# A change to a kernel

A Trainium2 kernel in Tile for eight cores. Each change is traced through the code before it is run; then its result is given, and at the end why.

## The inputs

From the reference program:

~~~python
kernel_name = 'mk_macaron_d1_jaxref_r4_a535d3'
~~~

The reference program's inputs, by name, type and shape, before any split over the cores:

~~~text
L0_attn_x: bfloat16 [1, 4096, 256]
L0_attn_WQ: bfloat16 [16, 16, 256]
L0_attn_WK: bfloat16 [16, 16, 256]
L0_attn_WV: bfloat16 [16, 16, 256]
L0_attn_WO: bfloat16 [16, 256, 16]
L0_ffn_W_exp: bfloat16 [256, 1024]
L0_ffn_b_exp: bfloat16 [1024]
L0_ffn_up_weights: bfloat16 [10, 512, 2, 2]
L0_ffn_up_bias: bfloat16 [1024]
L0_ffn_down_weights: bfloat16 [10, 512, 2, 2]
L0_ffn_W_con: bfloat16 [1024, 256]
L0_ffn_b_con: bfloat16 [256]
L0_ffn_down_bias: bfloat16 [256]
~~~

## The kernel

This version passes the check below.

~~~python
import numpy as np
import ml_dtypes
from concourse import mybir
import concourse.bass as bass
BF = mybir.dt.bfloat16
F32 = mybir.dt.float32
AF = mybir.ActivationFunctionType
ALU = mybir.AluOpType
SAFE = 57600.0
GROUP = [list(range(8))]
ALL8 = ("core_a", "core_b", "hbm")
EPS = 1e-5
def input_shard_spec():
    return {
        "L0_ffn_W_exp": (None, ALL8),
        "L0_ffn_b_exp": (ALL8,),
        "L0_ffn_up_bias": (ALL8,),
    }
def _bf(a):
    return np.ascontiguousarray(a).astype(ml_dtypes.bfloat16)
def _tables():
    p = np.arange(64)
    i = np.arange(128)
    rep = np.zeros((64, 14, 128), np.float32)
    for k in range(7):
        for ik in range(2):
            rep[:, 2 * k + ik, :] = ((p[:, None] >> k) == (i[None, :] >> (k + 1))) & (((i[None, :] >> k) & 1) == ik)
    msk = np.zeros((64, 128), np.float32)
    off = 0
    for k in range(7):
        s = 1 << k
        msk[:, off:off + s] = (p[:, None] & (s - 1)) == np.arange(s)[None, :]
        off += s
    fold = np.concatenate([rep.reshape(64, -1), msk], axis=1)
    ident = np.eye(128, dtype=np.float32)
    hmask = ((i[:, None] // 16) == np.arange(8)[None, :]).astype(np.float32)
    gen = np.concatenate([ident, hmask], axis=1)
    r = np.arange(128)
    causal = np.zeros((8, 128, 16), np.float32)
    sel = np.zeros((8, 128, 8), np.float32)
    for c in range(8):
        causal[c] = r[:, None] <= (16 * c + np.arange(16))[None, :]
        sel[c, :, c] = 1.0
    core = np.concatenate([causal, sel], axis=2)
    e16 = np.zeros((16, 8, 128), np.float32)
    for b in range(8):
        e16[b, b, :] = 1.0
        e16[8 + b, b, :] = 1.0
    past = np.zeros((8, 128, 8, 128), np.float32)
    p8, u16 = r // 16, r % 16
    for c in range(8):
        for t in range(8):
            past[c, :, t, :] = np.where((t < p8)[:, None] | ((t == p8)[:, None] & (r[None, :] <= (16 * c + u16)[:, None])), 0.0, -1e30)
    return _bf(fold), _bf(gen), _bf(core), _bf(e16.reshape(16, 1024)), _bf(past.reshape(8, 128, 1024))
def _zero_fill(eng, ap):
    eng.memset(ap, 0.0)
def kernel(tc, ins, outs):
    nc = tc.nc
    v, s, g, pe = nc.vector, nc.scalar, nc.gpsimd, nc.tensor
    ET = mybir.EngineType
    x = ins["L0_attn_x"]
    out = outs[0]
    t_fold, t_gen, t_core, t_e16, t_past = _tables()
    d_past = nc.inline_tensor(t_past, name="c_past")
    d_fold = nc.inline_tensor(t_fold, name="c_fold")
    d_gen = nc.inline_tensor(t_gen, name="c_gen")
    d_core = nc.inline_tensor(t_core, name="c_core")
    d_e16 = nc.inline_tensor(t_e16, name="c_esel")
    pid = nc.partition_id()
    with (
        tc.sbuf_pool(name="w", bufs=1) as wp,
        tc.sbuf_pool(name="a", bufs=2) as ap,
        tc.psum_pool(name="ps", bufs=2) as pp,
    ):
        def big():
            return pp.tile([128, 1536], F32, name="psS", tag="S", bufs=2)
        def misc(dt=F32, tag="m"):
            return pp.tile([128, 512 if dt == F32 else 1024], dt, name="psM", tag=tag, bufs=1)
        def bcast(dst, src, pat="R p f -> S p R f", **kw):
            return (dst, src, pat, kw)
        def gather(*items):
            with tc.collective(replica_groups=GROUP, shared_outs=[d[:] for d, _, _, _ in items], sems=len(items)) as cc:
                incs = [cc.remote_dma_broadcast_einops(d[:], sr, remote_sem=r, repeat=pat, **kw)
                        for r, (d, sr, pat, kw) in zip(cc.sems, items)]
                for r, inc, (d, _, _, _) in zip(cc.sems, incs, items):
                    cc.wait_inc(r, inc, acquire=[d[:]])
        wlo = wp.tile([64, 2, 7, 4], BF, name="wlo")
        for ud, nm in enumerate(("up", "down")):
            srcv = ins[f"L0_ffn_{nm}_weights"][0:7].rearrange("k (c p) a b -> c p k (a b)", c=8)
            nc.sync.dma_start(out=wlo[:, ud, :, :], in_=srcv[bass.ds(pid, 1)].rearrange("o p k e -> (o p) k e"))
        fold = wp.tile([64, 15 * 128], BF, name="fold", tag="r3")
        s.dma_start(out=fold[:], in_=d_fold[:, :])
        gen = wp.tile([128, 136], BF, name="gen")
        g.dma_start(out=gen[:], in_=d_gen[:, :])
        ident = gen[:, 0:128]
        hmask = gen[:, 128:136]
        wexp = wp.tile([128, 2, 128], BF, name="wexp")
        s.dma_start(out=wexp[:], in_=ins["L0_ffn_W_exp"][:, :].rearrange("(h p) i -> p h i", p=128))
        wexpT = wp.tile([128, 258], BF, name="wexpT")
        g.dma_start(out=wexpT[:, 256:257], in_=ins["L0_ffn_b_exp"][:].unsqueeze(1))
        whi = wp.tile([128, 2, 12, 4], BF, name="whi")
        for ud, nm in enumerate(("up", "down")):
            srcv = ins[f"L0_ffn_{nm}_weights"][7:10].rearrange("k (n p) a b -> p (k n) (a b)", p=128)
            g.dma_start(out=whi[:, ud, :, :], in_=srcv)
        core = wp.tile([128, 24], BF, name="core")
        nc.sync.dma_start(out=core[:], in_=d_core[bass.ds(pid, 1)].rearrange("o p f -> (o p) f"))
        causal = core[:, 0:16]
        sel = core[:, 16:24]
        xt = wp.tile([128, 4, 256], BF, name="xt")
        xv = x[0].rearrange("(i t c u) d -> i t c u d", i=4, t=8, c=8, u=16)
        for i in range(4):
            nc.sync.dma_start(out=xt[:, i, :], in_=xv[i, :, bass.ds(pid, 1), :, :])
        wcon = wp.tile([128, 8, 256], BF, name="wcon", tag="r0")
        g.dma_start(out=wcon[:], in_=ins["L0_ffn_W_con"][:, :].rearrange("(b p) n -> p b n", p=128))
        ub = wp.tile([128, 1], BF, name="ub")
        g.dma_start(out=ub[:], in_=ins["L0_ffn_up_bias"][:].unsqueeze(1))
        wqkv = wp.tile([128, 3, 2, 256], BF, name="wqkv", tag="r4")
        for j, nm in enumerate(("WQ", "WK", "WV")):
            nc.sync.dma_start(out=wqkv[:, j, :, :], in_=ins[f"L0_attn_{nm}"].rearrange("h k d -> (h k) d").rearrange("(m p) d -> p m d", p=128))
        brow = wp.tile([128, 256], BF, name="brow")
        v.memset(brow[:], 0.0)
        nc.sync.dma_start(out=brow[0:1, :], in_=ins["L0_ffn_b_con"][:].unsqueeze(0))
        nc.sync.dma_start(out=brow[1:2, :], in_=ins["L0_ffn_down_bias"][:].unsqueeze(0))
        esel = wp.tile([128, 1024], BF, name="esel")
        v.memset(esel[:], 0.0)
        nc.sync.dma_start(out=esel[0:16, :], in_=d_e16[:, :])
        wup = wp.tile([128, 8, 260], BF, name="wup")
        wdn = wp.tile([128, 8, 256], BF, name="wdn")
        bias16 = wp.tile([128, 128], BF, name="bias16")
        ones = wp.tile([128, 128], BF, name="ones")
        sq = [wp.tile([128, 4, 128], BF, name=f"sq{i}") for i in range(4)]
        nm = wp.tile([8, 4, 4], F32, name="nm")
        flag = wp.tile([128, 1], mybir.dt.int32, name="flag")
        expo = wp.tile([128, 4], F32, name="expo")
        hmf = wp.tile([128, 8], F32, name="hmf")
        wT = wp.tile([128, 3, 2, 256], BF, name="wT")
        woT = wp.tile([128, 2, 256], BF, name="woT")
        pdg = [wp.tile([128, 16, 128], BF, name=f"pdg{t}") for t in range(8)]
        x1 = [wp.tile([128, 256], F32, name=f"x1_{i}") for i in range(4)]
        x2 = [wp.tile([128, 256], F32, name=f"x2_{i}") for i in range(4)]
        qm = [wp.tile([128, 2, 8, 128], BF, name=f"qm{i}") for i in range(4)]
        kraw = [wp.tile([128, 8, 256], BF, name=f"kraw{i}") for i in range(4)]
        kall = [wp.tile([128, 2, 8, 128], BF, name=f"kall{i}") for i in range(4)]
        vall = [wp.tile([128, 8, 272], BF, name=f"vall{i}") for i in range(4)]
        xnT1 = [wp.tile([128, 2, 128], BF, name=f"xnT1_{i}") for i in range(4)]
        gT1 = [[wp.tile([128, 4, 128], BF, name=f"gT1_{i}_{q}") for q in range(2)] for i in range(4)]
        vl = [wp.tile([128, 16, 17], BF, name=f"vl{i}") for i in range(2)]
        def stats(src, mv):
            st = ap.tile([128, 6], F32, name="st", tag="st")
            v.bn_stats(st[:], src)
            v.bn_aggr(mv, st[:])
        def rstd_of(var, n):
            rs = ap.tile([128, n], F32, name="rs", tag="rs")
            ve = ap.tile([128, n], F32, name="ve", tag="ve")
            v.tensor_scalar(ve[:], var, EPS, None, op0=ALU.add)
            g.tensor_tensor(rs[:], ve[:], expo[:, 0:n], op=ALU.pow)
            return rs
        def norm(src, mean, rs):
            xn = ap.tile([128, 256], BF, name="xn", tag="xn")
            v.tensor_scalar(xn[:], src, mean, rs, op0=ALU.subtract, op1=ALU.mult)
            return xn
        def transp(xn, p):
            for h in range(2):
                pe.transpose(p[:, 128 * h:128 * (h + 1)], xn[:, 128 * h:128 * (h + 1)], ident)
        def two(p):
            return p[:, 0:256].rearrange("p (a b) -> p a b", a=2)
        def up_bias(ph, q):
            pe.matmul(ph[:, 0:512], lhsT=bias16[:], rhs=esel[:, 512 * q:512 * (q + 1)], start=True, stop=False, skip_group_check=True)
        def up_bank(xnT, ph, q, b0, b1, bias=True, first=True):
            for b in range(b0, b1):
                for h in range(2):
                    pe.matmul(ph[:, 128 * b:128 * (b + 1)], lhsT=wup[:, 4 * q + b, 128 * h:128 * (h + 1)], rhs=xnT[:, h, :],
                              start=(first and b == 0 and h == 0), stop=(not bias and b == 3 and h == 1), skip_group_check=True)
            if b1 == 4 and bias:
                pe.matmul(ph[:, 0:512], lhsT=bias16[:], rhs=esel[:, 512 * q:512 * (q + 1)], start=False, stop=True, skip_group_check=True)
        def down(gT, py, b0=0, b1=8):
            if b0 == 0:
                pe.matmul(py, lhsT=ones[:], rhs=brow[:], start=True, stop=False)
            for b in range(b0, b1):
                pe.matmul(py, lhsT=gT[b // 4][:, b % 4, :], rhs=wdn[:, b, :], start=False, stop=(b == 7))
        def warm(ps, n, k=128):
            for _ in range(n):
                pe.matmul(ps[:, 1024:1152], lhsT=ones[0:k, :], rhs=ones[0:k, :], start=True, stop=True, skip_group_check=True)
        def wide(ps, n):
            for _ in range(n):
                pe.matmul(ps[:, 1024:1536], lhsT=ones[:], rhs=esel[:, 0:512], start=True, stop=True, skip_group_check=True)
        with tc.manual_schedule(engines={ET.PE, ET.Activation, ET.DVE, ET.Pool}):
            s.preload_act_table(AF.Gelu)
            v.memset(ones[:], 1.0)
            idle = big()
            warm(idle, 30, 64)
            v.memset(bias16[:], 0.0)
            v.memset(expo[:], -0.5)
            for k in range(2):
                v.memset(vl[k][:, :, 16:17], 1.0)
            yT = wp.tile([128, 258], BF, name="yT")
            v.memset(yT[:, 257:258], 0.0)
            wul = wp.tile([128, 260], BF, name="wul")
            v.memset(wul[:, 258:260], 0.0)
            v.tensor_copy(hmf[:], hmask)
            pt = misc(BF)
            for h in range(2):
                pe.transpose(pt[:, 128 * h:128 * (h + 1)], wexp[:, h, :], ident)
            s.copy(wexpT[:, 0:256], pt[:, 0:256])
            mlo = [wp.tile([128, 128], BF, name=f"mlo{u}") for u in range(2)]
            mch = [wp.tile([128, 128], F32, name=f"mch{u}") for u in range(2)]
            mbase = 15 * 128 - 128
            def lowmat(u, fps, between=None):
                off = 0
                offs = []
                for k in range(7):
                    S = 1 << k
                    xk = wp.tile([64, S, 4], BF, name=f"xk{u}{k}")
                    v.tensor_tensor(xk[:], fold[:, mbase + S - 1:mbase + 2 * S - 1].unsqueeze(2).broadcast_to([64, S, 4]),
                                    wlo[:, u, k, :].unsqueeze(1).broadcast_to([64, S, 4]), op=ALU.mult)
                    xf = xk[:].rearrange("p b (e i) -> p (b e) i", i=2)
                    for ik in range(2):
                        pe.matmul(fps[:, off:off + 2 * S], lhsT=fold[:, (2 * k + ik) * 128:(2 * k + ik + 1) * 128],
                                  rhs=xf[:, :, ik], start=(ik == 0), stop=(ik == 1))
                    if k < 5:
                        warm(idle, 1, 64)
                    offs.append(off)
                    off += 2 * S
                if between:
                    between()
                cur, nxt = mch
                v.tensor_copy(cur[:, 0:2], fps[:, 0:2])
                for k in range(1, 7):
                    S = 1 << k
                    f = fps[:, offs[k]:offs[k] + 2 * S].rearrange("p (l e) -> p e l", e=2)
                    dst = (mlo[u] if k == 6 else nxt)[:, 0:2 * S].rearrange("p (e l) -> p e l", e=2)
                    v.tensor_tensor(dst, f, cur[:, 0:S].unsqueeze(1).broadcast_to([128, 2, S]), op=ALU.mult)
                    cur, nxt = nxt, cur
            lowmat(0, misc(tag="acc"))
            warm(idle, 24)
            h7 = whi[:, :, 0:4, :].rearrange("p u n (e i) -> p u n e i", e=2)
            h8 = whi[:, :, 4:8, :].rearrange("p u n (e i) -> p u n e i", e=2)
            h9 = whi[:, :, 8:12, :].rearrange("p u n (e i) -> p u n e i", e=2)
            chi = wp.tile([128, 2, 8, 8], F32, name="chi")
            c78 = wp.tile([128, 2, 8, 4], F32, name="c78")
            def chipath(u):
                for i9 in range(2):
                    for i8 in range(2):
                        c0 = 2 * i8 + 4 * i9
                        o = c78[:, u, c0:c0 + 2, :].rearrange("p i (b a) -> p i b a", b=2)
                        w7 = h7[:, u, i8 + 2 * i9, :, :].rearrange("p a i -> p i a").unsqueeze(2).broadcast_to([128, 2, 2, 2])
                        w8 = h8[:, u, 2 * i9:2 * i9 + 2, :, i8].rearrange("p a b -> p b a").unsqueeze(1).broadcast_to([128, 2, 2, 2])
                        g.tensor_tensor(o, w7, w8, op=ALU.mult)
                for i9 in range(2):
                    for j9 in range(2):
                        o = chi[:, u, 4 * i9:4 * i9 + 4, 4 * j9:4 * j9 + 4]
                        w9 = h9[:, u, :, j9, i9].unsqueeze(1).broadcast_to([128, 4, 4])
                        g.tensor_tensor(o, c78[:, u, 4 * i9:4 * i9 + 4, :], w9, op=ALU.mult)
            def wtrans(j, pq):
                for dh in range(2):
                    for m in range(2):
                        o = 512 * j + 256 * dh + 128 * m
                        pe.transpose(pq[:, o:o + 128], wqkv[:, j, m, 128 * dh:128 * (dh + 1)], ident)
            def wcopy(j, pq):
                s.copy(wT[:, j, :, :], pq[:, 512 * j:512 * (j + 1)].rearrange("p (a b) -> p a b", a=2))
            tmpc = wp.tile([128, 2, 8, 8], F32, name="tmpc")
            cown = wp.tile([128, 2, 8], F32, name="cown")
            selu = sel.unsqueeze(1).broadcast_to([128, 8, 8])
            def own(u):
                src = chi[:, u, :, :] if u == 0 else chi[:, u, :, :].rearrange("p a b -> p b a")
                v.tensor_tensor(tmpc[:, u, :, :], src, selu, op=ALU.mult)
                v.tensor_reduce(cown[:, u, :], tmpc[:, u, :, :], axis=mybir.AxisListType.X, op=ALU.add)
            chipath(0)
            for t in range(1, 5):
                _zero_fill(g, pdg[t][:, :, 0:16 * t])
            py = misc()
            pe.matmul(py[:, 0:257], lhsT=mlo[0][:], rhs=wexpT[:, 0:257], start=True, stop=True)
            warm(idle, 16)
            mv1 = wp.tile([128, 4, 2], F32, name="mv1")
            stats(xt[:, 0, :], mv1[:, 0, :])
            v.tensor_copy(yT[:, 0:257], py[:, 0:257])
            yall = wp.tile([128, 8, 258], BF, name="yall", tag="r1")
            cm = tc.collective(replica_groups=GROUP, shared_outs=[yall[:], wup[:], wdn[:]], sems=3)
            cc = cm.__enter__()
            def send(k, dst, src):
                inc = cc.remote_dma_broadcast_einops(dst[:], src, remote_sem=cc.sems[k], repeat="R p f -> S p R f")
                cc.wait_inc(cc.sems[k], inc, acquire=[dst[:]])
            send(0, yall, yT[:])
            own(0)
            diag = [wp.tile([128, 128], BF, name=f"diag{c}") for c in range(8)]
            for c in range(8):
                if c < 3:
                    v.tensor_scalar(diag[c][:], ident, cown[:, 0, c:c + 1], None, op0=ALU.mult)
                else:
                    s.activation(diag[c][:], ident, AF.Copy, scale=cown[:, 0, c:c + 1])
            chipath(1)
            _zero_fill(g, pdg[5][:, :, 0:80])
            rs1 = []
            bsum = wp.tile([128, 1], F32, name="bsum")
            zsb = wp.tile([128, 256], BF, name="zsb")
            dd = [wp.tile([128, n, 128], BF, name=f"diagd{k}", tag=f"og{k}") for k, n in enumerate((3, 5))]
            diag2 = [dd[0][:, c, :] if c < 3 else dd[1][:, c - 3, :] for c in range(8)]
            pu = misc()
            pbi = big()
            pz = []
            def between():
                own(1)
                for c in range(8):
                    if c < 3:
                        v.tensor_scalar(diag2[c], ident, cown[:, 1, c:c + 1], None, op0=ALU.mult)
                    else:
                        s.activation(diag2[c], ident, AF.Copy, scale=cown[:, 1, c:c + 1])
                stats(xt[:, 1, :], mv1[:, 1, :])
                rs1.append(rstd_of(mv1[:, 0:2, 1], 2))
                warm(idle, 6)
                for c in range(8):
                    pe.matmul(pbi[:, 0:1], lhsT=diag[c][:], rhs=yall[:, c, 256:257], start=(c == 0), stop=(c == 7))
                v.tensor_tensor(bsum[:], pbi[:, 0:1], ub[:], op=ALU.add)
                v.tensor_copy(wul[:, 256:257], bsum[:])
                v.tensor_tensor(wul[:, 257:258], bsum[:], wul[:, 256:257], op=ALU.subtract)
                for h in range(2):
                    for c in range(8):
                        pe.matmul(pu[:, 128 * h:128 * (h + 1)], lhsT=yall[:, c, 128 * h:128 * (h + 1)], rhs=diag[c][:], start=(c == 0), stop=(c == 7), skip_group_check=True)
                s.copy(wul[:, 0:256], pu[:, 0:256])
                send(1, wup, wul[:])
                pz.append(big())
                for c in range(8):
                    pe.matmul(pz[0][:, 0:256], lhsT=diag2[c], rhs=wcon[:, c, :], start=(c == 0), stop=(c == 7))
            lowmat(1, misc(tag="acc"), between)
            psl = pp.tile([128, 3072], BF, name="psL", tag="S", bufs=2)
            pwt = pp.tile([128, 3072], BF, name="psW", tag="S", bufs=2)
            wtrans(1, pwt)
            s.copy(zsb[:], pz[0][:, 0:256])
            wcopy(1, pwt)
            pd = misc(BF, tag="acc")
            pe.transpose(pd[:, 0:128], mlo[1][:], ident)
            mdT = wp.tile([128, 128], BF, name="mdT")
            v.tensor_copy(mdT[:], pd[:, 0:128])
            pw = misc()
            pe.matmul(pw[:, 0:256], lhsT=mdT[:], rhs=zsb[:], start=True, stop=True)
            wdl = wp.tile([128, 256], BF, name="wdl", tag="r6")
            s.copy(wdl[:], pw[:, 0:256])
            send(2, wdn, wdl[:])
            cm.__exit__(None, None, None)
            won = wp.tile([128, 2, 16, 16], BF, name="won", tag="r6")
            for m in range(2):
                nc.sync.dma_start(out=won[:, m, :, :], in_=ins["L0_attn_WO"][:, 128 * m:128 * (m + 1), :].rearrange("h p v -> p h v"))
            def ln1_norm(i):
                return norm(xt[:, i, :], mv1[:, i, 0:1], rs1[i // 2][:, i % 2:i % 2 + 1])
            def ln1_T(i, xn, p):
                transp(xn, p)
                v.tensor_copy(xnT1[i][:], two(p))
            ln1_T(0, ln1_norm(0), psl)
            for j in (2, 0):
                wtrans(j, pwt)
            for j in (2, 0):
                wcopy(j, pwt)
            bcol = wp.tile([128, 2, 8], BF, name="bcol")
            v.tensor_copy(bcol[:], wup[:, :, 256:258].rearrange("p b e -> p e b"))
            for t in range(6, 8):
                _zero_fill(g, pdg[t][:, :, 0:16 * t])
            def run(gen_, n=99):
                for _ in range(n):
                    if next(gen_, 0) == 0:
                        break
            def up_gelu(i):
                for q in range(2):
                    ph = big()
                    up_bank(xnT1[i], ph[:, 0:512], q, 0, 4)
                    s.activation(gT1[i][q][:], ph[:, 0:512].rearrange("p (a b) -> p a b", a=4), AF.Gelu)
                    yield
            pb = misc(BF)
            pe.transpose(pb[0:16, 0:128], bcol[:].rearrange("p e b -> p (e b)"), ident)
            v.tensor_copy(bias16[0:16, :], pb[0:16, 0:128])
            xn1 = ln1_norm(1)
            for i in (2, 3):
                stats(xt[:, i, :], mv1[:, i, :])
            rs1.append(rstd_of(mv1[:, 2:4, 1], 2))
            ug = [up_gelu(i) for i in range(4)]
            run(ug[0])
            ln1_T(1, xn1, misc(BF, "acc"))
            bfull = wp.tile([128, 8], F32, name="bfull")
            v.tensor_tensor(bfull[:], wup[:, :, 256], wup[:, :, 257], op=ALU.add)
            def qkv(i, tags=("m", "m"), hook=None):
                py = misc(tag=tags[0])
                for b in range(0, 6, 2):
                    down(gT1[i], py[:, 0:256], b, b + 2)
                    yield
                down(gT1[i], py[:, 0:256], 6, 8)
                v.scalar_tensor_tensor(x1[i][:], py[:, 0:256], 0.5, xt[:, i, :], op0=ALU.mult, op1=ALU.add)
                mv = ap.tile([128, 2], F32, name="mv", tag="mv")
                stats(x1[i][:], mv[:])
                rs = rstd_of(mv[:, 1:2], 1)
                if hook:
                    hook()
                xn = norm(x1[i][:], mv[:, 0:1], rs[:, 0:1])
                for _ in range(1 if i == 1 else 2):
                    yield
                p = misc(BF, tag=tags[1])
                transp(xn, p)
                xnT = ap.tile([128, 2, 128], BF, name="xnT2", tag="xnT2")
                v.tensor_copy(xnT[:], two(p))
                yield
                keep = []
                def squares():
                    g.tensor_tensor(sq[i][:, 0:2, :], keep[0][:], keep[0][:], op=ALU.mult)
                    g.tensor_tensor(sq[i][:, 2:4, :], kl[:].rearrange("p (a b) -> p a b", a=2), kl[:].rearrange("p (a b) -> p a b", a=2), op=ALU.mult)
                def qpart():
                    pq = misc(tag=tags[0])
                    for m in range(2):
                        for h in range(2):
                            pe.matmul(pq[:, 128 * m:128 * (m + 1)], lhsT=wT[:, 0, h, 128 * m:128 * (m + 1)], rhs=xnT[:, h, :], start=(h == 0), stop=(h == 1))
                    ql = ap.tile([128, 2, 128], BF, name="ql", tag="ql")
                    v.tensor_copy(ql[:], two(pq))
                    keep.append(ql)
                    for h in range(8):
                        if i == 0 and h < 2:
                            s.activation(qm[i][:, :, h, :], ql[:], AF.Copy, scale=hmf[:, h:h + 1])
                        else:
                            v.tensor_scalar(qm[i][:, :, h, :], ql[:], hmf[:, h:h + 1], None, op0=ALU.mult)
                        if i > 0 and h % 3 == 2:
                            yield
                if i > 0:
                    yield from qpart()
                    yield
                kl = ap.tile([128, 256], BF, name="kl", tag="kl")
                pk = misc(tag=tags[0])
                for m in range(2):
                    for h in range(2):
                        pe.matmul(pk[:, 128 * m:128 * (m + 1)], lhsT=wT[:, 1, h, 128 * m:128 * (m + 1)], rhs=xnT[:, h, :], start=(h == 0), stop=(h == 1))
                v.tensor_copy(kl[:], pk[:, 0:256])
                yield
                pv = misc(tag=tags[1])
                for h in range(2):
                    pe.matmul(pv[:, 0:256], lhsT=xnT[:, h, :], rhs=wT[:, 2, h, :], start=(h == 0), stop=(h == 1))
                vli = vl[i % 2]
                (s.copy if i == 0 else v.tensor_copy)(vli[:, :, 0:16], pv[:, 0:256].rearrange("p (a b) -> p a b", a=16))
                gather(bcast(kraw[i], kl[:]),
                       bcast(vall[i], vli[:].rearrange("p a b -> p (a b)"), "R (t u) f -> S (R u) t f", sizes=dict(t=8, u=16)))
                if i > 0:
                    squares()
                yield
                if i == 0:
                    for _ in qpart():
                        pass
                    squares()
            def place_k(i):
                for m in range(2):
                    v.tensor_copy(kall[i][:, m, :, :].rearrange("p t (r u) -> p t r u", r=8),
                                  kraw[i][:, :, 128 * m:128 * (m + 1)].rearrange("p r (t u) -> p t r u", t=8))
            def rest_T():
                p = misc(BF, "acc")
                for i in (2, 3):
                    for h in range(2):
                        pe.transpose(p[:, 256 * (i - 2) + 128 * h:256 * (i - 2) + 128 * (h + 1)], xn23[i - 2][:, 128 * h:128 * (h + 1)], ident)
                for i in (2, 3):
                    v.tensor_copy(xnT1[i][:], p[:, 256 * (i - 2):256 * (i - 1)].rearrange("p (a b) -> p a b", a=2))
            q0 = qkv(0, ("m", "acc"), rest_T)
            q1 = qkv(1)
            run(q0, 3)
            xn23 = [ln1_norm(i) for i in (2, 3)]
            run(q0, 1)
            run(ug[1])
            run(q0, 2)
            run(ug[2], 1)
            run(q0, 2)
            run(ug[2])
            run(q0)
            run(ug[3])
            s.preload_act_table(AF.Exp)
            place_k(0)
            run(q1, 4)
        def norms(i):
            pn = misc()
            pe.matmul(pn[0:8, 0:512], lhsT=hmask, rhs=sq[i][:].rearrange("p a b -> p (a b)"), start=True, stop=True)
            v.tensor_reduce(nm[:, i, :], pn[0:8, 0:512].rearrange("p (j f) -> p j f", j=4), axis=mybir.AxisListType.X, op=ALU.max)
            yield
        def verdict():
            nmx = wp.tile([8, 4], F32, name="nmx")
            v.tensor_reduce(nmx[:], nm[:].rearrange("p i j -> p j i"), axis=mybir.AxisListType.X, op=ALU.max)
            nall = wp.tile([8, 8, 4], F32, name="nall")
            gather(bcast(nall, nmx[:]))
            nch = wp.tile([8, 4], F32, name="nch")
            v.tensor_reduce(nch[:], nall[:].rearrange("p r j -> p j r"), axis=mybir.AxisListType.X, op=ALU.max)
            prod = wp.tile([8, 2], F32, name="prod")
            v.tensor_tensor(prod[:], nch[:, 0:2], nch[:, 2:4], op=ALU.mult)
            ok = wp.tile([8, 2], BF, name="ok")
            v.tensor_scalar(ok[:], prod[:], SAFE, None, op0=ALU.is_le)
            for _ in range(6):
                yield
            pn = misc()
            pe.matmul(pn[:, 0:2], lhsT=ones[0:8, :], rhs=ok[:], start=True, stop=True)
            cnt = wp.tile([128, 1], F32, name="cnt")
            v.tensor_reduce(cnt[:], pn[:, 0:2], axis=mybir.AxisListType.X, op=ALU.add)
            v.tensor_scalar(flag[:], cnt[:], 15.5, None, op0=ALU.is_lt)
            yield
        def wo_rows():
            pq = misc(BF)
            for hh in range(2):
                for m in range(2):
                    pe.transpose(pq[:, 256 * hh + 128 * m:256 * hh + 128 * (m + 1)], won[:, m, 8 * hh:8 * (hh + 1), :].rearrange("p a b -> p (a b)"), ident)
            v.tensor_copy(woT[:], pq[:, 0:512].rearrange("p (a b) -> p a b", a=2))
            yield
        def units_of(i):
            quads = [(T, qd) for T in range(8 * i) for qd in range(4)]
            full = []
            k = 0
            while k < len(quads):
                n = 2 if (len(quads) - k) in (2, 4) else 3
                full.append(("f", i, quads[k:k + n]))
                k += n
            q4 = lambda tt: [(tt, h, 4) for h in range(0, 16, 4)]
            d0, d1, d2 = q4(0), q4(1), q4(2)
            dg = [[(7, 0, 16), d0[0], d0[1]], [(6, 0, 16), d0[2], d0[3]], [(5, 0, 8), (5, 8, 8), d1[0]], [(4, 0, 8), (4, 8, 8), d1[1]],
                  [d1[2], d1[3], (3, 12, 4)], [(3, 0, 6), (3, 6, 6), d2[0]], [d2[1], d2[2], d2[3]]]
            return full + [("d", i, banks) for banks in dg]
        units = [u for i in range(4) for u in units_of(i)]
        last_of = {}
        first_of = {}
        for a, u in enumerate(units):
            last_of[u[1]] = a
            first_of.setdefault(u[1], a)
        def score(u):
            ps = big()
            i = u[1]
            if u[0] == "f":
                for b, (T, qd) in enumerate(u[2]):
                    m, j = qd // 2, qd % 2
                    pe.matmul(ps[:, 512 * b:512 * (b + 1)], lhsT=kall[T // 8][:, m, T % 8, :], rhs=qm[i][:, m, 4 * j:4 * j + 4, :], start=True, stop=True)
            else:
                for b, (tt, h0, nh) in enumerate(u[2]):
                    lo = 16 * tt
                    n = 128 - lo
                    for m in range(2):
                        ha, hb = max(h0, 8 * m), min(h0 + nh, 8 * m + 8)
                        if ha < hb:
                            pe.matmul(ps[:, 512 * b + (ha - h0) * n:512 * b + (hb - h0) * n], lhsT=kall[i][:, m, tt, :],
                                      rhs=qm[i][:, m, ha - 8 * m:hb - 8 * m, lo:128], start=True, stop=True, skip_group_check=True)
            return ps
        def expo_of(u, ps):
            i = u[1]
            if u[0] == "f":
                nb = len(u[2])
                pt = ap.tile([128, 12, 128], BF, name="pt", tag="pt", bufs=3)
                s.activation(pt[:, 0:4 * nb, :], ps[:, 0:512 * nb].rearrange("p (a b) -> p a b", b=128), AF.Exp, scale=0.25)
                return [(T, 4 * qd + a, pt[:, 4 * b + a, :]) for b, (T, qd) in enumerate(u[2]) for a in range(4)]
            items = []
            b = 0
            while b < len(u[2]):
                tt, h0, nh = u[2][b]
                c = 1
                while b + c < len(u[2]) and u[2][b + c][0] == tt and u[2][b + c][2] == nh:
                    c += 1
                lo = 16 * tt
                n = 128 - lo
                h1 = h0 + c * nh
                src = ps[:, 512 * b:512 * (b + c)].rearrange("p (c f) -> p c f", c=c)[:, :, 0:nh * n].rearrange("p c (a q) -> p c a q", q=n)
                s.activation(pdg[tt][:, h0:h1, lo:128].rearrange("p (c a) q -> p c a q", c=c), src, AF.Exp, scale=0.25)
                with tc.high_priority():
                    v.tensor_tensor(pdg[tt][:, h0:h1, lo:lo + 16], pdg[tt][:, h0:h1, lo:lo + 16],
                                    causal.unsqueeze(1).broadcast_to([128, h1 - h0, 16]), op=ALU.mult)
                items += [(8 * i + tt, h, pdg[tt][:, h, :]) for h in range(h0, h1)]
                b += c
            return items
        accs = {}
        def weigh(a, items):
            i = units[a][1]
            st = a == first_of[i]
            if st:
                accs[i] = misc(tag="acc")
            for k, (T, h, p) in enumerate(items):
                pe.matmul(accs[i][:, 17 * h:17 * h + 17], lhsT=p, rhs=vall[T // 8][:, T % 8, 17 * h:17 * h + 17],
                          start=(st and k == 0), stop=(a == last_of[i] and k == len(items) - 1), skip_group_check=True)
        def normalize(i):
            accv = accs[i][:, 0:272].rearrange("p (a b) -> p a b", a=16)
            rec = ap.tile([128, 16], F32, name="rec", tag="rec")
            v.reciprocal(rec[:], accv[:, :, 16])
            at = ap.tile([128, 16, 16], BF, name="at", tag="at")
            v.tensor_tensor(at[:], accv[:, :, 0:16], rec[:].unsqueeze(2).broadcast_to([128, 16, 16]), op=ALU.mult)
            return at
        hpre = [wp.tile([128, 1024], F32, name=f"hpre{i}", tag=f"r{i}") for i in range(3)]
        xnT3 = [wp.tile([128, 2, 128], BF, name=f"xnT3_{i}") for i in range(4)]
        def post(i, at):
            p = misc(BF)
            transp(at[:].rearrange("p a b -> p (a b)"), p)
            aT = ap.tile([128, 2, 128], BF, name="aT", tag="aT")
            v.tensor_copy(aT[:], two(p))
            yield
            po = misc()
            for h in range(2):
                pe.matmul(po[:, 0:256], lhsT=aT[:, h, :], rhs=woT[:, h, :], start=(h == 0), stop=(h == 1))
            v.tensor_tensor(x2[i][:], po[:, 0:256], x1[i][:], op=ALU.add)
            yield from second_half(i, i < 3)
        def second_half(i, spread):
            mv = ap.tile([128, 2], F32, name="mv", tag="mv")
            stats(x2[i][:], mv[:])
            rs = rstd_of(mv[:, 1:2], 1)
            xn = norm(x2[i][:], mv[:, 0:1], rs[:, 0:1])
            yield
            yield
            p = misc(BF)
            transp(xn, p)
            v.tensor_copy(xnT3[i][:], two(p))
            yield
            if spread:
                for q in range(2):
                    ph = misc()
                    for b in range(4):
                        up_bank(xnT3[i], ph[:, :], q, b, b + 1, False)
                        if b == 1:
                            yield
                    v.tensor_tensor(hpre[i][:, 512 * q:512 * (q + 1)].rearrange("p (b f) -> p b f", b=4), ph[:, :].rearrange("p (b f) -> p b f", b=4),
                                    bfull[:, 4 * q:4 * q + 4].unsqueeze(2).broadcast_to([128, 4, 128]), op=ALU.add)
                    yield
        og = [wp.tile([128, 8, 256], BF, name=f"og{i}", tag=f"og{i}") for i in range(4)]
        def attend_max(i, past):
            nb = 2 * (i + 1)
            at = ap.tile([128, 16, 16], BF, name="ats", tag="ats", bufs=1)
            for m in range(2):
                with tc.For_i(0, 8) as h:
                    def scores(kb):
                        c, t0 = kb // 2, 4 * (kb % 2)
                        ps = misc()
                        pe.matmul(ps[:, 0:512], lhsT=qm[i][:].rearrange("p m h q -> p (m h q)")[:, bass.ds(h * 128 + 1024 * m, 128)],
                                  rhs=kall[c][:, m, t0:t0 + 4, :], start=True, stop=True)
                        if c < i:
                            return ps[:, 0:512]
                        sm = wp.tile([128, 512], F32, name="sm", tag="r4")
                        v.tensor_tensor(sm[:], ps[:, 0:512], past[:, 128 * t0:128 * t0 + 512], op=ALU.add)
                        return sm[:]
                    mx = ap.tile([128, 8], F32, name="mx", tag="mx", bufs=1)
                    for kb in range(nb):
                        v.tensor_reduce(mx[:, kb:kb + 1], scores(kb), axis=mybir.AxisListType.X, op=ALU.max)
                    nmax = ap.tile([128, 2], F32, name="nmax", tag="nmax", bufs=1)
                    v.tensor_reduce(nmax[:, 0:1], mx[:, 0:nb], axis=mybir.AxisListType.X, op=ALU.max)
                    v.tensor_scalar(nmax[:, 1:2], nmax[:, 0:1], -0.25, None, op0=ALU.mult)
                    o = ap.tile([128, 17], F32, name="o", tag="o", bufs=1)
                    v.memset(o[:], 0.0)
                    for kb in range(nb):
                        c, t0 = kb // 2, 4 * (kb % 2)
                        pb_ = wp.tile([128, 512], BF, name="pb", tag="r5")
                        s.activation(pb_[:], scores(kb), AF.Exp, scale=0.25, bias=nmax[:, 1:2])
                        pT = misc(BF)
                        for t in range(4):
                            pe.transpose(pT[:, 128 * t:128 * (t + 1)], pb_[:, 128 * t:128 * (t + 1)], ident)
                        pk_ = ap.tile([128, 512], BF, name="pk", tag="pk", bufs=1)
                        v.tensor_copy(pk_[:], pT[:, 0:512])
                        po = misc()
                        for t in range(4):
                            pe.matmul(po[:, 0:17], lhsT=pk_[:, 128 * t:128 * (t + 1)],
                                      rhs=vall[c][:, t0 + t, bass.ds(h * 17 + 136 * m, 17)], start=(t == 0), stop=(t == 3))
                        v.tensor_tensor(o[:], po[:, 0:17], o[:], op=ALU.add)
                    rc = ap.tile([128, 1], F32, name="rc", tag="rc", bufs=1)
                    v.reciprocal(rc[:], o[:, 16:17])
                    v.tensor_scalar(at[:].rearrange("p a b -> p (a b)")[:, bass.ds(h * 16 + 128 * m, 16)], o[:, 0:16], rc[:, 0:1], None, op0=ALU.mult)
            p = misc(BF)
            transp(at[:].rearrange("p a b -> p (a b)"), p)
            aT = ap.tile([128, 2, 128], BF, name="aTs", tag="aTs", bufs=1)
            v.tensor_copy(aT[:], two(p))
            po = misc()
            for h in range(2):
                pe.matmul(po[:, 0:256], lhsT=aT[:, h, :], rhs=woT[:, h, :], start=(h == 0), stop=(h == 1))
            return po[:, 0:256]
        def with_max():
            past = wp.tile([128, 1024], BF, name="past", tag="r3")
            g.dma_start(out=past[:], in_=d_past[bass.ds(pid, 1)].rearrange("o p f -> (o p) f"))
            sends = []
            for i in range(4):
                v.tensor_tensor(x2[i][:], attend_max(i, past), x1[i][:], op=ALU.add)
                for _ in second_half(i, False):
                    pass
                for q in range(2):
                    ph = misc()
                    up_bank(xnT3[i], ph[:, :], q, 0, 4)
                    s.activation(gT1[i][q][:], ph[:, :].rearrange("p (a b) -> p a b", a=4), AF.Gelu)
                sends.append(emit(i, gT1[i]))
            gather(*sends)
            for i in range(4):
                store(g, i)
        def store(eng, i):
            eng.dma_start(out=out[0, 1024 * i:1024 * (i + 1), :].rearrange("(t q) d -> q t d", t=8), in_=og[i][:])
        def emit(i, gt, py=None):
            for r in emit_steps(i, gt, misc() if py is None else py, 8):
                pass
            return r
        def emit_steps(i, gt, py, n):
            for b in range(0, 8, n):
                down(gt, py[:, 0:256], b, b + n)
                if b + n < 8:
                    yield
            xo = ap.tile([128, 256], BF, name="xo", tag="xo", bufs=4)
            v.scalar_tensor_tensor(xo[:], py[:, 0:256], 0.5, x2[i][:], op0=ALU.mult, op1=ALU.add)
            yield bcast(og[i], xo[:], "R (t u) f -> S (R u) t f", sizes=dict(t=8, u=16))
        with tc.manual_schedule(engines={ET.PE, ET.Activation}):
            fill = [q1, qkv(2), qkv(3), wo_rows()]
            sc = {}
            placed = {0}
            def ensure(u):
                if u[0] == "d" and u[1] not in placed:
                    placed.add(u[1])
                    place_k(u[1])
            for a in range(2):
                ensure(units[a])
                sc[a] = score(units[a])
            prev = None
            for a, u in enumerate(units):
                items = expo_of(u, sc.pop(a))
                if a + 2 < len(units):
                    ensure(units[a + 2])
                    sc[a + 2] = score(units[a + 2])
                if prev is not None:
                    weigh(a - 1, prev)
                    if a - 1 == last_of[units[a - 1][1]]:
                        i = units[a - 1][1]
                        fill.append(post(i, normalize(i)))
                        if i == 1:
                            fill += [norms(j) for j in range(4)] + [verdict()]
                prev = items
                if u[0] == "f" or u[1] == 0:
                    while fill and next(fill[0], 0) == 0:
                        fill.pop(0)
            assert not fill
            idle = big()
            wide(idle, 3)
            weigh(len(units) - 1, prev)
            wide(idle, 3)
            p3 = post(3, normalize(3))
            for i in range(3):
                for q in range(2):
                    s.activation(gT1[i][q][:], hpre[i][:, 512 * q:512 * (q + 1)].rearrange("p (a b) -> p a b", a=4), AF.Gelu)
            next(p3)
            e0 = emit_steps(0, gT1[0], misc(tag="acc"), 4)
            next(e0)
            next(p3)
            sends = [next(e0)]
            sends.append(emit(1, gT1[1], idle))
            ph = big()
            for q in range(2):
                up_bias(ph[:, 512 * q:512 * (q + 1)], q)
            for _ in range(2):
                next(p3)
            e2 = emit_steps(2, gT1[2], misc(tag="acc"), 4)
            next(e2)
            for q in range(2):
                up_bank(xnT3[3], ph[:, 512 * q:512 * (q + 1)], q, 0, 4, False, False)
                s.activation(gT1[3][q][:], ph[:, 512 * q:512 * (q + 1)].rearrange("p (a b) -> p a b", a=4), AF.Gelu)
            sends.append(next(e2))
            e3 = emit_steps(3, gT1[3], misc(), 4)
            next(e3)
            sends.append(next(e3))
            gather(*sends)
        for i in range(4):
            store(nc.sync, i)
        big_scores = nc.values_load(flag[0:1, 0:1], min_val=0, max_val=1)
        with tc.If(big_scores > 0):
            with_max()
~~~

## The check

Each version is built for the chip and then run in the instruction-level simulator with its race detector on. The run must end, and the outputs must be finite and agree with the reference within bounds. A version can fail by a data race, a semaphore race, a deadlock, NaN or inf, wrong values, a read of memory that it has not written, or a refusal by the build. The simulator fills memory that was never written with NaN and refuses most reads of bytes that still belong to an earlier tile. Tile gives a tile its slot at its first write; tiles of one tag take their slots in the order in which the code first writes them, while other ready work may be reordered; a deadlock over slots is found when the kernel is built.

## Change 1, to the kernel above

~~~diff
--- before.py
+++ after.py
@@ -10,6 +10,11 @@
 GROUP = [list(range(8))]
 ALL8 = ("core_a", "core_b", "hbm")
 EPS = 1e-5
+A2, A1, A0 = -4.397398545334325, 12.565577226188042, -18.12401652014158
+LOG2C3 = -4.179934553807125
+LOG2E4 = 0.36067376022224085
+MAGIC = 12582912.0 + 256.0 + 127.0
+NSIDE = {2: 4, 3: 6}
 def input_shard_spec():
     return {
         "L0_ffn_W_exp": (None, ALL8),
@@ -496,8 +501,29 @@
                     pe.transpose(pq[:, 256 * hh + 128 * m:256 * hh + 128 * (m + 1)], won[:, m, 8 * hh:8 * (hh + 1), :].rearrange("p a b -> p (a b)"), ident)
             v.tensor_copy(woT[:], pq[:, 0:512].rearrange("p (a b) -> p a b", a=2))
             yield
+        side = {}
+        def side_exp(i, T, qd):
+            m, j = qd // 2, qd % 2
+            ps = misc()
+            pe.matmul(ps[:, 0:512], lhsT=kall[T // 8][:, m, T % 8, :], rhs=qm[i][:, m, 4 * j:4 * j + 4, :], start=True, stop=True)
+            yt = wp.tile([128, 2, 512], F32, name="se_yt", tag="og2")
+            y, t = yt[:, 0, :], yt[:, 1, :]
+            w = wp.tile([128, 512], F32, name="se_w", tag="og3")
+            pd = wp.tile([128, 4, 128], BF, name="pd", tag=f"og{len(side[i]) % 2}")
+            v.tensor_scalar(y, ps[:, 0:512], LOG2E4, LOG2C3, op0=ALU.mult, op1=ALU.add)
+            v.tensor_scalar(t, y, MAGIC, None, op0=ALU.add)
+            v.scalar_tensor_tensor(y, t, MAGIC, y, op0=ALU.subtract, op1=ALU.subtract)
+            ti = t.bitcast(mybir.dt.int32)
+            v.tensor_scalar(ti, ti, 23, None, op0=ALU.logical_shift_left)
+            v.scalar_tensor_tensor(w[:], y, A2, y, op0=ALU.add, op1=ALU.mult)
+            v.scalar_tensor_tensor(w[:], w[:], A1, y, op0=ALU.add, op1=ALU.mult)
+            v.scalar_tensor_tensor(pd[:].rearrange("p a b -> p (a b)"), w[:], A0, t, op0=ALU.add, op1=ALU.mult)
+            return [(T, 4 * qd + a, pd[:, a, :]) for a in range(4)]
         def units_of(i):
             quads = [(T, qd) for T in range(8 * i) for qd in range(4)]
+            ns = NSIDE.get(i, 0)
+            side[i] = [(i, T, qd) for T, qd in quads[len(quads) - ns:]]
+            quads = quads[:len(quads) - ns]
             full = []
             k = 0
             while k < len(quads):
@@ -558,14 +584,14 @@
                 b += c
             return items
         accs = {}
-        def weigh(a, items):
+        def weigh(a, items, ends=True):
             i = units[a][1]
             st = a == first_of[i]
             if st:
                 accs[i] = misc(tag="acc")
             for k, (T, h, p) in enumerate(items):
                 pe.matmul(accs[i][:, 17 * h:17 * h + 17], lhsT=p, rhs=vall[T // 8][:, T % 8, 17 * h:17 * h + 17],
-                          start=(st and k == 0), stop=(a == last_of[i] and k == len(items) - 1), skip_group_check=True)
+                          start=(st and k == 0), stop=(ends and a == last_of[i] and k == len(items) - 1), skip_group_check=True)
         def normalize(i):
             accv = accs[i][:, 0:272].rearrange("p (a b) -> p a b", a=16)
             rec = ap.tile([128, 16], F32, name="rec", tag="rec")
@@ -607,7 +633,7 @@
                     v.tensor_tensor(hpre[i][:, 512 * q:512 * (q + 1)].rearrange("p (b f) -> p b f", b=4), ph[:, :].rearrange("p (b f) -> p b f", b=4),
                                     bfull[:, 4 * q:4 * q + 4].unsqueeze(2).broadcast_to([128, 4, 128]), op=ALU.add)
                     yield
-        og = [wp.tile([128, 8, 256], BF, name=f"og{i}", tag=f"og{i}") for i in range(4)]
+        og = []
         def attend_max(i, past):
             nb = 2 * (i + 1)
             at = ap.tile([128, 16, 16], BF, name="ats", tag="ats", bufs=1)
@@ -698,6 +724,8 @@
                 ensure(units[a])
                 sc[a] = score(units[a])
             prev = None
+            held = []
+            free_at = 0
             for a, u in enumerate(units):
                 items = expo_of(u, sc.pop(a))
                 if a + 2 < len(units):
@@ -705,19 +733,25 @@
                     sc[a + 2] = score(units[a + 2])
                 if prev is not None:
                     weigh(a - 1, prev)
+                    if held and held[0][0] <= a:
+                        weigh(a - 1, held.pop(0)[1], False)
                     if a - 1 == last_of[units[a - 1][1]]:
                         i = units[a - 1][1]
                         fill.append(post(i, normalize(i)))
                         if i == 1:
                             fill += [norms(j) for j in range(4)] + [verdict()]
                 prev = items
-                if u[0] == "f" or u[1] == 0:
+                if u[0] == "f" and side[u[1]] and a >= free_at and a > first_of[u[1]] + 1:
+                    held.append((a + 5, side_exp(*side[u[1]].pop(0))))
+                    free_at = a + 4
+                elif (u[0] == "f" or u[1] in (0, 2)):
                     while fill and next(fill[0], 0) == 0:
                         fill.pop(0)
-            assert not fill
+            assert not fill and not held and not any(side.values()), (len(fill), held, side)
             idle = big()
             wide(idle, 3)
             weigh(len(units) - 1, prev)
+            og += [wp.tile([128, 8, 256], BF, name=f"og{i}", tag=f"og{i}") for i in range(4)]
             wide(idle, 3)
             p3 = post(3, normalize(3))
             for i in range(3):
~~~

### Trace

1. Hunks in order.
 - Constants A2, A1, A0, LOG2C3, LOG2E4, MAGIC and `NSIDE = {2: 4, 3: 6}`.
 - New `side_exp`: a PSUM tile from `misc()` (tag "m"), `se_yt` in tag og2, `se_w` in og3, `pd` in og0/og1, and seven DVE instructions.
 - `units_of` takes the last 4 quads of i=2 and the last 6 of i=3 out of the full units.
 - `weigh` gains `ends`.
 - `og` becomes an empty list, filled later.
 - The main loop gains `held` and `free_at`, calls `side_exp` in place of a fill step, and lets fill steps run on the diagonal units of i=2.
 - The final assert is widened, and the `og` tiles are made after the last `weigh`.

2. Arithmetic. MAGIC = 12582912 + 383 is exact in fp32. After `t = y + MAGIC`, the low nine bits of t hold 383 + n = 256 + 127 + n. The shift by 23 leaves sign 1 and exponent 127 + n, so t reads as -2^n. Before the shift, y becomes (t - MAGIC) - y = -f. The cubic in -f with A0 = -18.12 is minus the cubic in f, and the product with -2^n is positive. 2^-4.18 = 0.0552 = 1/18.12, so LOG2C3 cancels the scaling. The shift runs on an int32 view; the Trainium skill says bit-vector mode passes raw bits, which covers the DVE shift. The values are sound.

3. Operands. DVE reads `ps` in PSUM as its only PSUM input and writes SBUF, which is legal. `pd` is a bf16 SBUF output. Sizes: `se_yt` is 2*512*4 = 4096 B, equal to an og tile (8*256*2 = 4096 B); `se_w` is 2048 B and `pd` 1024 B. The tags do not grow.

4. SBUF slots of og0/og1. The pop happens before `len(side[i]) % 2` is read, so i=2 gives lengths 3, 2, 1, 0, that is og1, og0, og1, og0; i=3 starts with 5, og1. A `pd` made at trip a is weighed at a+5, and the next user of its slot comes no sooner than a+8. Its release therefore precedes its successor in the code. The late `og` tiles have their first writes in the closing gather, after all `pd` users. `og +=` sits in the same function as `og = []`, so the name resolves.

5. Units, by count. i=0 gives 7 diagonal units, a = 0..6. i=1 has 32 quads: ten threes and one two make 11 full units, a = 7..17, then diagonals 18..24. i=2 has 64 - 4 = 60 quads: 20 full units, a = 25..44, then diagonals 45..51. i=3 has 96 - 6 = 90 quads: 30 full, a = 52..81, then diagonals 82..88. The accumulator start still falls on `first_of[i]` with k=0. `ends=False` applies to the side weighs, which happen before the diagonal end of their i.

6. The PSUM tile of `side_exp`. `ps = misc()` asks for tag "m" with `bufs=1`. The three PSUM tags use S 2*3 banks, m 1 and acc 1, all 8 banks, so no second "m" slot exists. Question: can a fill generator be suspended with an "m" tile still open when `side_exp` issues its matmul? Two generators hold one across a yield: `qkv`, whose `py = misc(tag=tags[0])` spans `for b in range(0, 6, 2): down(...); yield`, and `second_half`, whose `ph` spans `if b == 1: yield`.

7. Fill steps by hand. A generator yields None, so each eligible trip takes exactly one yield; an exhausted generator is popped and its successor advances in the same trip.
 - q1 has 10 yields: 3 in the down loop, 1, 1 after `xnT2`, 2 in `qpart`, 1, 1 after `kl`, 1 last. `run(q1, 4)` took 4, leaving 6.
 - `qkv(2)` and `qkv(3)` have 11 each, because of `range(1 if i == 1 else 2)`.
 - a = 0..5: the 6 remaining yields of q1. a = 6: q1 ends, `qkv(2)` yield 1.
 - a = 7..16: `qkv(2)` yields 2..11. a = 17: it ends, `qkv(3)` yield 1 (after down 0..2).
 - a = 18..24: diagonal units of i=1; `u[1] in (0, 2)` is false, no step.

8. a = 25: `first_of[2]` = 25, and `a > first_of[u[1]] + 1` means a > 26, false; the elif runs, `qkv(3)` yield 2 (after down 2..4). a = 26: again false, `qkv(3)` yield 3 (after down 4..6). a = 27: full unit of i=2, `side[2]` has 4 entries, free_at = 0, 27 > 26: `side_exp` runs. At this point `py` of `qkv(3)` has received brow and blocks 0..5. Its `down(gT1[i], py[:, 0:256], 6, 8)` and its only reader, the `scalar_tensor_tensor` into `x1[3]`, have not been issued. `qkv(3)` was made with default tags ("m", "m"), so `py` is in the "m" slot.

9. Consequence. The side matmul is the first write of a new "m" tile, so it needs the single slot, which frees only after `py`'s last accessor. That accessor waits on the matmuls of `down(..., 6, 8)`, issued at a = 28. The loop lies in `with tc.manual_schedule(engines={ET.PE, ET.Activation})`, so PE keeps code order: the side matmul stands ahead of those matmuls. It waits for a release that needs PE work behind it. Could the scheduler hoist the down matmuls? The manual order on PE excludes that. Could the slot count be larger through the pool's `bufs=2`? `misc` passes `bufs=1` explicitly. The cycle stands.

10. Did the old code have the same pattern? Other "m" users ran only as fill steps, and a fill generator is finished before the next starts; the rest of the loop uses tags S and acc. So no foreign "m" request fell inside an open `py`; the new call is the first.

11. Later trips, briefly. At a = 31 `qkv(3)` has reached yield 6, where the transposed tile is already copied out; at a = 35 it is at yield 9, with `pq` already read. Those instants are harmless, but trip 27 precedes them.

12. Weighing. Arithmetic, sizes, SBUF slots and accumulation flags hold. The one-slot PSUM tag "m" is requested at a = 27 while the accumulating `py` of `qkv(3)` is open and its completion lies behind the request on PE. This follows from fixed counts, not from timing, so the build's slot scheduling is expected to report a deadlock before anything can run.

Verdict before the run: it deadlocks (chance of passing: 4 in 100).

### Result

The version deadlocked.

~~~text
concourse.bass_interp.DeadlockException: Deadlock detected!
Tile psM_1491 (needed by I-1492, InstMatmult from kernel.py::508) is waiting for a slot of tag 'm' of pool 'ps' (bufs=1); all of that tag's slots are held by psM_1245.
If the tiles on a line above must be live at the same time, raise bufs= for their tag or give some of them another tag.
Core 0, ins I-1496, InstTensorScalarPtr from kernel.py::513 deadlocked waiting for instruction I-1492, InstMatmult from kernel.py::508 to complete in instruction I-1496
Core 0, ins I-1497, InstTensorScalarPtr from kernel.py::514 deadlocked waiting for instruction I-1496, InstTensorScalarPtr from kernel.py::513 to complete in instruction I-1497
Core 0, ins I-1498, InstTensorScalarPtr from kernel.py::515 deadlocked waiting for instruction I-1497, InstTensorScalarPtr from kernel.py::514 to complete in instruction I-1498
Core 0, ins I-1498, InstTensorScalarPtr from kernel.py::515 deadlocked waiting for instruction I-1496, InstTensorScalarPtr from kernel.py::513 to complete in instruction I-1498
Core 0, ins I-1499, InstTensorScalarPtr from kernel.py::517 deadlocked waiting for instruction I-1497, InstTensorScalarPtr from kernel.py::514 to complete in instruction I-1499
Core 0, ins I-1499, InstTensorScalarPtr from kernel.py::517 deadlocked waiting for instruction I-1498, InstTensorScalarPtr from kernel.py::515 to complete in instruction I-1499
Core 0, ins I-1500, InstTensorScalarPtr from kernel.py::518 deadlocked waiting for instruction I-1498, InstTensorScalarPtr from kernel.py::515 to complete in instruction I-1500
Core 0, ins I-1501, InstTensorScalarPtr from kernel.py::519 deadlocked waiting for instruction I-1500, InstTensorScalarPtr from kernel.py::518 to complete in instruction I-1501
Core 0, ins I-1501, InstTensorScalarPtr from kernel.py::519 deadlocked waiting for instruction I-1498, InstTensorScalarPtr from kernel.py::515 to complete in instruction I-1501
Core 0, ins I-1
~~~

## Trying a fix

Steps 8 and 9 found this: psM_1491 is the `ps` whose matmul I-1492 (line 508) stands at a = 27, and psM_1245 is likely the open `py` of `qkv(3)`. I-1496 onwards only follow; the message is cut. `side_exp` must wait until no fill step holds "m", including `ph` in `second_half`.

~~~diff
--- before.py
+++ after.py
@@ -386,5 +386,5 @@
                 for b in range(0, 6, 2):
                     down(gT1[i], py[:, 0:256], b, b + 2)
-                    yield
+                    yield True
                 down(gT1[i], py[:, 0:256], 6, 8)
                 v.scalar_tensor_tensor(x1[i][:], py[:, 0:256], 0.5, xt[:, i, :], op0=ALU.mult, op1=ALU.add)
@@ -630,5 +630,5 @@
                         up_bank(xnT3[i], ph[:, :], q, b, b + 1, False)
                         if b == 1:
-                            yield
+                            yield True
                     v.tensor_tensor(hpre[i][:, 512 * q:512 * (q + 1)].rearrange("p (b f) -> p b f", b=4), ph[:, :].rearrange("p (b f) -> p b f", b=4),
                                     bfull[:, 4 * q:4 * q + 4].unsqueeze(2).broadcast_to([128, 4, 128]), op=ALU.add)
@@ -727,4 +727,5 @@
             held = []
             free_at = 0
+            open_m = None
             for a, u in enumerate(units):
                 items = expo_of(u, sc.pop(a))
@@ -742,9 +743,12 @@
                             fill += [norms(j) for j in range(4)] + [verdict()]
                 prev = items
-                if u[0] == "f" and side[u[1]] and a >= free_at and a > first_of[u[1]] + 1:
+                if u[0] == "f" and side[u[1]] and not open_m and a >= free_at and a > first_of[u[1]] + 1:
                     held.append((a + 5, side_exp(*side[u[1]].pop(0))))
                     free_at = a + 4
                 elif (u[0] == "f" or u[1] in (0, 2)):
-                    while fill and next(fill[0], 0) == 0:
+                    while fill:
+                        open_m = next(fill[0], 0)
+                        if open_m != 0:
+                            break
                         fill.pop(0)
             assert not fill and not held and not any(side.values()), (len(fill), held, side)
~~~

Side units move to a = 28, 32, 36, 40 and 54, 58, 62, 66, 70, 74, each with "m" closed. The last weighs fall at 45 and 79, inside their accumulators. Fill has 75 eligible trips, 10 taken, leaving 65; its 64 yields and the final exhaustion need exactly 65, ending at a = 81. That exact fit holds by count. The remaining risk is a fault in the int32 shift or the late `og` tiles that the deadlock hid. Chance of passing: 85 in 100.

The patched version passed the check.

The run confirms that the deadlock over "m" is gone and that nothing hidden behind it fails the check; the patched version was not run on a chip. It also bears out that psM_1245 was the `py` of `qkv(3)`: at a = 27 the patch only puts the fill step with the last `down` matmuls and the read of `py` ahead of the first side matmul, and no other "m" tile was open there. The patch cures the fault and keeps all ten side units, the first four one trip later. By the counts, the `yield True` in `second_half` never bars a side unit here, so the run does not prove that hunk.

## Why change 1 failed

The deciding rule is that a one-slot PSUM tile frees its slot only after its last accessor. With PE's order fixed by `manual_schedule`, a new request for that tag must not stand ahead of the PE work which that accessor needs. The rule comes from the code and the message.

The kernel before the change was protected because in this loop only fill steps asked for "m", and one generator ran to its end before the next began.

On a chip. The build stops while the instructions are being ordered, so no program exists and nothing reaches a chip.

The trace in hindsight. Steps 6 to 9 decided it: the single "m" slot, the count to a = 27, and PE's kept order. A recount of the yields and of the unit ranges in steps 5 and 7 agrees with them. The pass of the patched version supports steps 2 to 5 on arithmetic, sizes, SBUF slots and accumulation flags, with the first four side units one trip later than in the failing version. No step rested on left-out lines.

To carry over. When new work is slipped between the steps of suspended generators, check for each yield which tiles are still open and whether they fill all the slots of their tag. New work that asks for that tag on an engine whose order is fixed by hand deadlocks if the slot frees only after work that stands behind it on that engine.
